# A change to a kernel

A Trainium2 kernel in Tile for eight cores. Each change is traced through the code before it is run; then its result is given, and at the end why.

## The inputs

From the reference program:

~~~python
kernel_name = 'mk_seq_postln_d2_jaxref_r8_34c032'
~~~

The reference program's inputs, by name, type and shape, before any split over the cores:

~~~text
L0_attn_hidden_states: bfloat16 [2, 512, 512]
L0_attn_Wq: bfloat16 [4096, 512]
L0_attn_bq: bfloat16 [4096]
L0_attn_Wk: bfloat16 [1024, 512]
L0_attn_bk: bfloat16 [1024]
L0_attn_Wv: bfloat16 [1024, 512]
L0_attn_bv: bfloat16 [1024]
L0_attn_Wo: bfloat16 [512, 4096]
L0_attn_M: bfloat16 [8, 128, 128]
L0_attn_z: bfloat16 [8, 128]
L0_ffn_w_gate: bfloat16 [1376, 512]
L0_ffn_w_up: bfloat16 [1376, 512]
L0_ffn_w_down: bfloat16 [512, 1376]
L1_attn_Wqkv: bfloat16 [512, 384]
L1_attn_bqkv: bfloat16 [384]
L1_attn_Wo: bfloat16 [128, 512]
L1_attn_bo: bfloat16 [512]
L1_ffn_w_gate: bfloat16 [1376, 512]
L1_ffn_w_up: bfloat16 [1376, 512]
L1_ffn_w_down: bfloat16 [512, 1376]
~~~

## The kernel

This version passes the check below.

~~~python
import concourse.bass as bass
from concourse import mybir
from concourse.masks import make_identity
A = mybir.AluOpType
AF = mybir.ActivationFunctionType
BF = mybir.dt.bfloat16
F32 = mybir.dt.float32
ALL = ("core_a", "core_b", "hbm")
TRUNC = 0.5 - 2.0**-16
MAGIC = 1.5 * 2.0**23
def input_shard_spec():
    return {
        "L0_attn_Wq": (ALL, None),
        "L0_attn_bq": (ALL,),
        "L0_attn_Wo": (None, ALL),
        "L0_attn_M": (ALL, None, None),
        "L0_attn_z": (ALL, None),
        "L0_ffn_w_gate": (ALL, None),
        "L0_ffn_w_up": (ALL, None),
        "L0_ffn_w_down": (ALL, None),
        "L1_ffn_w_gate": (ALL, None),
        "L1_ffn_w_up": (ALL, None),
        "L1_ffn_w_down": (ALL, None),
    }
def kernel(tc, ins, outs):
    nc = tc.nc
    V, S, G, T, SP = nc.vector, nc.scalar, nc.gpsimd, nc.tensor, nc.sync
    out = outs[0]
    with tc.sbuf_pool(name="sb", bufs=1) as sb, tc.psum_pool(
        name="tp", bufs=2
    ) as tpp, tc.psum_pool(name="acc", bufs=6) as accp:
        def tile(shape, dt, name):
            return sb.tile(shape, dt, name=name)
        def section(*sends):
            sems = [(tc.alloc_semaphore(s[0] + "_r"), tc.alloc_semaphore(s[0] + "_l")) for s in sends]
            done = {}
            for (rs, ls), s in zip(sems, sends):
                done[rs, 16] = [s[1]]
                done[ls, 16] = [s[3]]
            with tc.tile_critical(done=done):
                for (rs, ls), (name, dst, dst_ap, src, src_ap, kw) in zip(sems, sends):
                    G.remote_dma_broadcast_einops(dst_ap, src_ap, remote_sem=rs, local_sem=ls, **kw)
        def acc(name):
            return accp.tile([128, 512], F32, name=name, tag="acc")
        def tp():
            return tpp.tile([128, 1024], BF, name="tpt", tag="tp")
        def vcopy(o, i):
            V.tensor_copy(o, i)
        def scopy(o, i):
            S.activation(o, i, AF.Copy)
        xall = tile([128, 8, 512], BF, "xall")
        wq = tile([128, 512], BF, "wq")
        wo = tile([128, 4, 512], BF, "wo")
        m_sb = tile([128, 128], BF, "m_sb")
        z_sb = tile([128, 1], BF, "z_sb")
        bq_sb = tile([128, 1], BF, "bq_sb")
        wn = {}
        for layer in (0, 1):
            for nm in ("gate", "up"):
                wn[layer, nm] = tile([86, 2, 512], BF, f"w{layer}{nm}")
            wn[layer, "down"] = tile([64, 1376], BF, f"w{layer}down")
        wqkv = tile([128, 4, 384], BF, "wqkv")
        wo1 = tile([128, 512], BF, "wo1")
        bqk = tile([128, 2], BF, "bqk")
        bv = tile([128, 128], BF, "bv")
        bo = tile([128, 512], BF, "bo")
        xr = ins["L0_attn_hidden_states"][:, :, :].flatten_outer_dims().rearrange("(r p) c -> p r c", p=128)
        SP.dma_start(out=xall[:, 0:2, :], in_=xr[:, 0:2, :])
        S.dma_start(out=wq[:], in_=ins["L0_attn_Wq"][0:128, :])
        SP.dma_start(out=xall[:, 2:4, :], in_=xr[:, 2:4, :])
        S.dma_start(out=xall[:, 4:6, :], in_=xr[:, 4:6, :])
        SP.dma_start(out=xall[:, 6:8, :], in_=xr[:, 6:8, :])
        S.dma_start(out=bq_sb[:], in_=ins["L0_attn_bq"][0:128].unsqueeze(1))
        S.dma_start(out=z_sb[:], in_=ins["L0_attn_z"][:, :].rearrange("o d -> d o"))
        SP.dma_start(out=m_sb[:], in_=ins["L0_attn_M"][0])
        SP.dma_start(out=wo[:], in_=ins["L0_attn_Wo"][:, :].rearrange("(t p) c -> p t c", p=128))
        def load_ffn(layer):
            for nm in ("gate", "up"):
                SP.dma_start(out=wn[layer, nm][:], in_=ins[f"L{layer}_ffn_w_{nm}"][:, :].rearrange("(a p) c -> p a c", p=86))
            SP.dma_start(out=wn[layer, "down"][:], in_=ins[f"L{layer}_ffn_w_down"][:, :])
        load_ffn(0)
        WO = tile([128, 8, 512], BF, "WO")
        WGU = {}
        WD = {}
        for layer in (0, 1):
            for nm in ("gate", "up"):
                WGU[layer, nm] = tile([128, 4 * 1376 + 32], BF, f"W{layer}{nm}")
            WD[layer] = [tile([128, 8, 6, 64], BF, f"W{layer}downA"), tile([128, 8, 5, 64], BF, f"W{layer}downB")]
        KV = tile([128, 8, 256], BF, "KV")
        RT = tile([128, 8, 128], BF, "RT")
        OUT = tile([128, 8, 512], BF, "OUT")
        wjunk = tile([128, 16], BF, "wjunk")
        WJ = tile([128, 8, 16], BF, "WJ")
        zeros = tile([128, 512], BF, "zeros")
        V.memset(zeros[:], 0.0)
        G.memset(wjunk[:], 0.0)
        ident = tile([128, 128], BF, "ident")
        make_identity(nc, ident[:])
        mhalf = tile([128, 1], F32, "mhalf")
        dum = tile([128, 1], F32, "dum")
        V.memset(mhalf[:], -0.5)
        V.memset(dum[:], 0.0)
        with tc.manual_schedule():
            def table(f):
                S.activation(dum[:], dum[:], f)
            def warm(n):
                p = acc("warm")
                for _ in range(n):
                    T.matmul(p[:], zeros[:, 0:128], zeros[:], start=True, stop=True)
            table(AF.Exp)
            for layer in (0, 1):
                for nm in ("gate", "up"):
                    G.memset(WGU[layer, nm][:, 4 * 1376 :], 0.0)
            section(("warm", WJ, WJ[:], wjunk, wjunk[:], dict(repeat="R p f -> S p R f")))
            warm(8)
            def transpose4(src, dst, evac):
                p = tp()
                for k in range(4):
                    T.transpose(p[:, k * 128 : (k + 1) * 128], src[:, k * 128 : (k + 1) * 128], ident[:])
                evac(dst, p[:, 0:512])
            def prep_gu(layer, nm, evac):
                src = wn[layer, nm]
                p = tp()
                for k in range(4):
                    for a in range(2):
                        T.transpose(p[:, k * 172 + a * 86 : k * 172 + (a + 1) * 86],
                                    src[:, a, k * 128 : (k + 1) * 128], ident[0:86, 0:86])
                st = tile([128, 688], BF, f"s{layer}{nm}")
                evac(st[:], p[:, 0:688])
                dst = WGU[layer, nm]
                return (f"g{layer}{nm}", dst, dst[:, 0 : 4 * 1376].rearrange("p (k r j) -> p k r j", k=4, r=8), st, st[:],
                        dict(repeat="R p (k j) -> S p k R j", sizes={"k": 4}))
            def prep_d(layer, evac):
                src = wn[layer, "down"]
                p = tp()
                for c in range(11):
                    n = 128 if c < 10 else 96
                    T.transpose(p[0:n, c * 64 : (c + 1) * 64], src[:, c * 128 : c * 128 + n], ident[0:64, 0:64])
                sa = tile([128, 384], BF, f"s{layer}da")
                sb_ = tile([128, 320], BF, f"s{layer}db")
                G.memset(sb_[64:128, 256:320], 0.0)
                evac(sa[:], p[:, 0:384])
                evac(sb_[:, 0:256], p[:, 384:640])
                evac(sb_[0:96, 256:320], p[0:96, 640:704])
                return [(f"d{layer}{i}", w, w[:].rearrange("p r c j -> p r (c j)"), s, s[:], dict(repeat="R p f -> S p R f"))
                        for i, (w, s) in enumerate(zip(WD[layer], (sa, sb_)))]
            wqT = tile([128, 512], BF, "wqT")
            xT = tile([128, 4, 1024], BF, "xT")
            bqf = tile([128, 1], F32, "bqf")
            sig = tile([128, 1024], BF, "sig")
            def x_transpose(j, evac):
                p = tp()
                for k in range(4):
                    for a in range(2):
                        T.transpose(p[:, k * 256 + a * 128 : k * 256 + (a + 1) * 128],
                                    xall[:, 2 * j + a, k * 128 : (k + 1) * 128], ident[:])
                evac(xT[:, :, j * 256 : (j + 1) * 256], p[:].rearrange("p (k t) -> p k t", k=4))
            def q_half(half):
                pq = acc("pq")
                for k in range(4):
                    T.matmul(pq[:], wqT[:, k * 128 : (k + 1) * 128], xT[:, k, half * 512 : (half + 1) * 512],
                             start=(k == 0), stop=(k == 3))
                e = tile([128, 512], F32, f"e{half}")
                r = tile([128, 512], F32, f"r{half}")
                S.activation(e[:], pq[:], AF.Exp, bias=bqf[:])
                V.tensor_scalar(r[:], pq[:], bqf[:], 0.0, A.add, A.max)
                V.scalar_tensor_tensor(sig[:, half * 512 : (half + 1) * 512], e[:], 1.0, r[:], A.min, A.add)
            def num_half(half):
                pden = acc("pden")
                pn = acc("pn")
                for c in range(4):
                    T.matmul(pden[:, c : c + 1], sig[:, half * 512 + c * 128 : half * 512 + (c + 1) * 128], z_sb[:],
                             start=True, stop=True)
                for c in range(4):
                    T.matmul(pn[:, c * 128 : (c + 1) * 128], sig[:, half * 512 + c * 128 : half * 512 + (c + 1) * 128],
                             m_sb[:], start=True, stop=True)
                den = tile([128, 4], F32, f"den{half}")
                V.tensor_scalar(den[:], pden[:, 0:4], 1e-6, None, A.add)
                V.reciprocal(den[:], den[:])
                ret = tile([128, 4, 128], BF, f"ret{half}")
                V.tensor_tensor(ret[:], pn[:].rearrange("p (h e) -> p h e", h=4),
                                den[:].unsqueeze(2).broadcast_to((128, 4, 128)), A.mult)
                return ret
            retT = tile([128, 1024], BF, "retT")
            x_transpose(0, vcopy)
            transpose4(wq, wqT[:], scopy)
            x_transpose(1, vcopy)
            vcopy(bqf[:], bq_sb[:])
            q_half(0)
            x_transpose(2, scopy)
            x_transpose(3, scopy)
            q_half(1)
            ret0 = num_half(0)
            ret1 = num_half(1)
            pwo = acc("pwo")
            for t in range(4):
                for g in range(4):
                    T.matmul(pwo[:, t * 128 : (t + 1) * 128], wo[:, t, g * 128 : (g + 1) * 128], ident[:],
                             start=(g == 0), stop=(g == 3))
            woT = tile([128, 512], BF, "woT")
            scopy(woT[:], pwo[:])
            transpose4(ret0[:].rearrange("p h e -> p (h e)"), retT[:, 0:512], scopy)
            transpose4(ret1[:].rearrange("p h e -> p (h e)"), retT[:, 512:1024], vcopy)
            sends = [
                ("wo", WO, WO[:], woT, woT[:], dict(repeat="R p f -> S p R f")),
                ("a2a", RT, RT[:], retT, retT[:].rearrange("p (s t) -> p s t", s=8), dict(rearrange="R p S t -> S p R t")),
                prep_gu(0, "gate", scopy),
                prep_gu(0, "up", vcopy),
                *prep_d(0, scopy),
            ]
            section(*sends)
            pid = T.snap(T.partition_id())
            po = acc("po")
            T.matmul(po[:], ident[:], xall[:, bass.ds(pid, 1), :], start=True, stop=False)
            for h in range(8):
                T.matmul(po[:], RT[:, h, :], WO[:, h, :], start=False, stop=(h == 7))
            def layer_norm(y, name):
                st = tile([128, 6], F32, name + "st")
                mv = tile([128, 2], F32, name + "mv")
                rs = tile([128, 1], F32, name + "rs")
                xb = tile([128, 512], BF, name + "xb")
                V.bn_stats(st[:], y[:])
                V.bn_aggr(mv[:], st[:])
                V.tensor_scalar(rs[:], mv[:, 1:2], 1e-5, None, A.add)
                G.tensor_tensor(rs[:], rs[:], mhalf[:], A.pow)
                V.tensor_scalar(xb[:], y[:], mv[:, 0:1], rs[:], A.subtract, A.mult)
                return xb, mv, rs
            def residual(y, mv, rs, name):
                xf = tile([128, 512], F32, name)
                V.tensor_scalar(xf[:], y[:], mv[:, 0:1], rs[:], A.subtract, A.mult)
                return xf
            x1b, mv1, rs1 = layer_norm(po, "l0")
            table(AF.Silu)
            for t in (wn[1, "gate"], wn[1, "up"], wn[1, "down"], wqkv, wo1, bqk, bv, bo):
                V.memset(t[0:1, 0:1] if len(t.shape) == 2 else t[0:1, 0, 0:1], 0.0)
            load_ffn(1)
            SP.dma_start(out=wqkv[:], in_=ins["L1_attn_Wqkv"][:, :].rearrange("(t p) c -> p t c", p=128))
            SP.dma_start(out=bqk[:], in_=ins["L1_attn_bqkv"][0:256].rearrange("(a d) -> d a", d=128))
            SP.dma_start(out=bv[:], in_=ins["L1_attn_bqkv"][256:384].partition_broadcast(128))
            SP.dma_start(out=wo1[:], in_=ins["L1_attn_Wo"][:, :])
            SP.dma_start(out=bo[:], in_=ins["L1_attn_bo"][:].partition_broadcast(128))
            GROUPS = ((0, 2), (2, 5), (5, 8), (8, 11))
            def ffn(layer, xb, mid=None):
                xT = tile([128, 512], BF, f"xT{layer}")
                transpose4(xb, xT[:], vcopy)
                if mid is not None:
                    mid()
                inter = tile([128, 11, 128], BF, f"inter{layer}")
                qs = []
                def finish(g):
                    q, s, n, io = qs[g]
                    V.scalar_tensor_tensor(q[:, 0:n], s[:, 0:n], -TRUNC, q[:, 0:n], A.mult, A.add)
                    V.tensor_scalar(q[:, 0:n], q[:, 0:n], MAGIC, MAGIC + 127.0, A.add, A.min)
                    V.tensor_scalar(io, q[:, 0:n], MAGIC - 128.0, MAGIC, A.max, A.subtract)
                for g, (c0, c1) in enumerate(GROUPS):
                    n = 128 * (c1 - c0)
                    ps = {}
                    for nm in ("gate", "up"):
                        w = WGU[layer, nm]
                        p = ps[nm] = acc("p" + nm)
                        for c in range(c0, c1):
                            for k in range(4):
                                T.matmul(p[:, (c - c0) * 128 : (c - c0 + 1) * 128],
                                         w[:, k * 1376 + c * 128 : k * 1376 + (c + 1) * 128],
                                         xT[:, k * 128 : (k + 1) * 128], start=(k == 0), stop=(k == 3))
                    sg = tile([128, 384], F32, f"sg{g}")
                    S.activation(sg[:, 0:n], ps["gate"][:, 0:n], AF.Silu, scale=1.0 / 128 if layer == 0 else 1.0)
                    io = inter[:, c0:c1, :].rearrange("p c t -> p (c t)")
                    if layer == 1:
                        V.tensor_tensor(io, ps["up"][:, 0:n], sg[:, 0:n], A.mult)
                    else:
                        q = tile([128, 384], F32, f"q{g}")
                        s = tile([128, 384], F32, f"sn{g}")
                        V.tensor_tensor(q[:, 0:n], ps["up"][:, 0:n], sg[:, 0:n], A.mult)
                        S.activation(s[:, 0:n], q[:, 0:n], AF.Sign)
                        qs.append((q, s, n, io))
                        if g:
                            finish(g - 1)
                if layer == 0:
                    finish(len(GROUPS) - 1)
                pd = acc("pd")
                for c in range(11):
                    n = 128 if c < 10 else 96
                    w = WD[layer][0][0:n, :, c, :] if c < 6 else WD[layer][1][0:n, :, c - 6, :]
                    T.matmul(pd[:], inter[0:n, c, :], w, start=(c == 0), stop=(c == 10))
                return pd
            res = {}
            def mid0():
                res["x1f"] = residual(po, mv1, rs1, "x1f")
            pd = ffn(0, x1b, mid0)
            table(AF.Exp)
            sn = tile([128, 512], F32, "sn")
            dq = tile([128, 512], F32, "dq")
            y1 = tile([128, 512], F32, "y1")
            S.activation(sn[:], pd[:], AF.Sign)
            V.scalar_tensor_tensor(dq[:], sn[:], -TRUNC / 128, pd[:], A.mult, A.add)
            V.tensor_scalar(dq[:], dq[:], 128.0, MAGIC, A.mult, A.add)
            V.tensor_scalar(dq[:], dq[:], MAGIC + 127.0, MAGIC - 128.0, A.min, A.max)
            V.scalar_tensor_tensor(y1[:], dq[:], -MAGIC, res["x1f"][:], A.add, A.add)
            w1 = [prep_gu(1, "gate", scopy), prep_gu(1, "up", scopy), *prep_d(1, scopy)]
            section(w1[0])
            x2b, mv2, rs2 = layer_norm(y1, "l1")
            x2T = tile([128, 512], BF, "x2T")
            transpose4(x2b, x2T[:], vcopy)
            pk = acc("pk")
            for k in range(4):
                T.matmul(pk[:, 0:128], wqkv[:, k, 128:256], x2T[:, k * 128 : (k + 1) * 128], start=(k == 0), stop=(k == 3))
            pv = acc("pv")
            for k in range(4):
                T.matmul(pv[:, 0:128], x2T[:, k * 128 : (k + 1) * 128], wqkv[:, k, 256:384], start=(k == 0), stop=(k == 3))
            pqq = acc("pqq")
            for k in range(4):
                T.matmul(pqq[:, 0:128], wqkv[:, k, 0:128], x2T[:, k * 128 : (k + 1) * 128], start=(k == 0), stop=(k == 3))
            kv = tile([128, 256], BF, "kv")
            qT = tile([128, 128], BF, "qT")
            bqkf = tile([128, 2], F32, "bqkf")
            V.tensor_scalar(kv[:, 0:128], pk[:, 0:128], bqk[:, 1:2], None, A.add)
            V.tensor_tensor(kv[:, 128:256], pv[:, 0:128], bv[:], A.add)
            section(("kv", KV, KV[:], kv, kv[:], dict(repeat="R p f -> S p R f")), *w1[1:])
            V.tensor_scalar(qT[:], pqq[:, 0:128], bqk[:, 0:1], None, A.add)
            x2f = residual(y1, mv2, rs2, "x2f")
            xb2 = tile([128, 512], F32, "xb2")
            V.tensor_tensor(xb2[:], x2f[:], bo[:], A.add)
            base = T.snap((T.partition_id() // 4) * 4)
            psc = acc("psc")
            T.matmul(psc[:], qT[:], KV[:, bass.ds(base, 4), 0:128], start=True, stop=True)
            mx = tile([128, 1], F32, "mx")
            isq = 128.0**-0.5
            V.tensor_reduce(mx[:], psc[:], mybir.AxisListType.X, A.max)
            V.tensor_scalar(mx[:], mx[:], -isq, None, A.mult)
            P = tile([128, 512], BF, "P")
            rsum = tile([128, 1], F32, "rsum")
            S.activation(P[:], psc[:], AF.Exp, bias=mx[:], scale=isq, accum_out=rsum[:])
            table(AF.Silu)
            V.reciprocal(rsum[:], rsum[:])
            PT = tile([128, 512], BF, "PT")
            transpose4(P, PT[:], vcopy)
            pav = acc("pav")
            for k in range(4):
                T.matmul(pav[:, 0:128], KV[:, bass.ds(base + k, 1), 128:256], PT[:, k * 128 : (k + 1) * 128],
                         start=(k == 0), stop=(k == 3))
            oT = tile([128, 128], BF, "oT")
            vcopy(oT[:], pav[:, 0:128])
            pao = acc("pao")
            T.matmul(pao[:], oT[:], wo1[:], start=True, stop=True)
            y2 = tile([128, 512], F32, "y2")
            V.scalar_tensor_tensor(y2[:], pao[:], rsum[:], xb2[:], A.mult, A.add)
            x3b, mv3, rs3 = layer_norm(y2, "l2")
            def mid1():
                res["x3f"] = residual(y2, mv3, rs3, "x3f")
            pd = ffn(1, x3b, mid1)
            y3 = tile([128, 512], F32, "y3")
            V.tensor_tensor(y3[:], pd[:], res["x3f"][:], A.add)
            ob, _, _ = layer_norm(y3, "l3")
            section(("fin", OUT, OUT[:], ob, ob[:], dict(repeat="R p f -> S p R f")))
            of = out[:, :, :].flatten_outer_dims().rearrange("(r p) f -> p r f", p=128)
            SP.dma_start(out=of, in_=OUT[:])
~~~

## The check

Each version is built for the chip and then run in the instruction-level simulator with its race detector on. The run must end, and the outputs must be finite and agree with the reference within bounds. A version can fail by a data race, a semaphore race, a deadlock, NaN or inf, wrong values, a read of memory that it has not written, or a refusal by the build. The simulator fills memory that was never written with NaN and refuses most reads of bytes that still belong to an earlier tile. Tile gives a tile its slot at its first write; tiles of one tag take their slots in the order in which the code first writes them, while other ready work may be reordered; a deadlock over slots is found when the kernel is built.

## Change 1, to the kernel above

~~~diff
--- before.py
+++ after.py
@@ -31,15 +31,13 @@
     ) as tpp, tc.psum_pool(name="acc", bufs=6) as accp:
         def tile(shape, dt, name):
             return sb.tile(shape, dt, name=name)
-        def section(*sends):
-            sems = [(tc.alloc_semaphore(s[0] + "_r"), tc.alloc_semaphore(s[0] + "_l")) for s in sends]
-            done = {}
-            for (rs, ls), s in zip(sems, sends):
-                done[rs, 16] = [s[1]]
-                done[ls, 16] = [s[3]]
-            with tc.tile_critical(done=done):
-                for (rs, ls), (name, dst, dst_ap, src, src_ap, kw) in zip(sems, sends):
-                    G.remote_dma_broadcast_einops(dst_ap, src_ap, remote_sem=rs, local_sem=ls, **kw)
+        class Gathered:
+            def __init__(self, name, dst, dst_ap, src_ap, **kw):
+                self.dst = dst
+                self.sem = tc.alloc_semaphore(name)
+                G.remote_dma_broadcast_einops(dst_ap, src_ap, remote_sem=self.sem, **kw)
+            def wait(self, eng, sixteen):
+                eng.wait_ge(self.sem, sixteen, synchronizes=[eng.lower_ap(self.dst[:])])
         def acc(name):
             return accp.tile([128, 512], F32, name=name, tag="acc")
         def tp():
@@ -53,7 +51,7 @@
         wo = tile([128, 4, 512], BF, "wo")
         m_sb = tile([128, 128], BF, "m_sb")
         z_sb = tile([128, 1], BF, "z_sb")
-        bq_sb = tile([128, 1], BF, "bq_sb")
+        bq_sb = tile([2, 128], BF, "bq_sb")
         wn = {}
         for layer in (0, 1):
             for nm in ("gate", "up"):
@@ -64,14 +62,19 @@
         bqk = tile([128, 2], BF, "bqk")
         bv = tile([128, 128], BF, "bv")
         bo = tile([128, 512], BF, "bo")
+        zeros = tile([128, 512], BF, "zeros")
+        ones = tile([2, 512], BF, "ones")
+        V.memset(bq_sb[:], 1.0)
+        V.memset(zeros[:], 0.0)
+        V.memset(ones[:], 1.0)
         xr = ins["L0_attn_hidden_states"][:, :, :].flatten_outer_dims().rearrange("(r p) c -> p r c", p=128)
         SP.dma_start(out=xall[:, 0:2, :], in_=xr[:, 0:2, :])
-        S.dma_start(out=wq[:], in_=ins["L0_attn_Wq"][0:128, :])
+        SP.dma_start(out=wq[:], in_=ins["L0_attn_Wq"][0:128, :])
         SP.dma_start(out=xall[:, 2:4, :], in_=xr[:, 2:4, :])
         S.dma_start(out=xall[:, 4:6, :], in_=xr[:, 4:6, :])
         SP.dma_start(out=xall[:, 6:8, :], in_=xr[:, 6:8, :])
-        S.dma_start(out=bq_sb[:], in_=ins["L0_attn_bq"][0:128].unsqueeze(1))
-        S.dma_start(out=z_sb[:], in_=ins["L0_attn_z"][:, :].rearrange("o d -> d o"))
+        SP.dma_start(out=bq_sb[0:1, :], in_=ins["L0_attn_bq"][0:128].unsqueeze(0))
+        SP.dma_start(out=z_sb[:], in_=ins["L0_attn_z"][:, :].rearrange("o d -> d o"))
         SP.dma_start(out=m_sb[:], in_=ins["L0_attn_M"][0])
         SP.dma_start(out=wo[:], in_=ins["L0_attn_Wo"][:, :].rearrange("(t p) c -> p t c", p=128))
         def load_ffn(layer):
@@ -91,12 +94,14 @@
         OUT = tile([128, 8, 512], BF, "OUT")
         wjunk = tile([128, 16], BF, "wjunk")
         WJ = tile([128, 8, 16], BF, "WJ")
-        zeros = tile([128, 512], BF, "zeros")
-        V.memset(zeros[:], 0.0)
+        t16 = T.to_reg(16)
+        sp16 = SP.to_reg(16)
         G.memset(wjunk[:], 0.0)
         ident = tile([128, 128], BF, "ident")
         make_identity(nc, ident[:])
         mhalf = tile([128, 1], F32, "mhalf")
+        minus1 = tile([128, 1], F32, "minus1")
+        V.memset(minus1[:], -1.0)
         dum = tile([128, 1], F32, "dum")
         V.memset(mhalf[:], -0.5)
         V.memset(dum[:], 0.0)
@@ -111,8 +116,8 @@
             for layer in (0, 1):
                 for nm in ("gate", "up"):
                     G.memset(WGU[layer, nm][:, 4 * 1376 :], 0.0)
-            section(("warm", WJ, WJ[:], wjunk, wjunk[:], dict(repeat="R p f -> S p R f")))
-            warm(8)
+            Gathered("warm", WJ, WJ[:], wjunk[:], repeat="R p f -> S p R f")
+            warm(10)
             def transpose4(src, dst, evac):
                 p = tp()
                 for k in range(4):
@@ -128,8 +133,8 @@
                 st = tile([128, 688], BF, f"s{layer}{nm}")
                 evac(st[:], p[:, 0:688])
                 dst = WGU[layer, nm]
-                return (f"g{layer}{nm}", dst, dst[:, 0 : 4 * 1376].rearrange("p (k r j) -> p k r j", k=4, r=8), st, st[:],
-                        dict(repeat="R p (k j) -> S p k R j", sizes={"k": 4}))
+                return lambda: Gathered(f"g{layer}{nm}", dst, dst[:, 0 : 4 * 1376].rearrange("p (k r j) -> p k r j", k=4, r=8),
+                                        st[:], repeat="R p (k j) -> S p k R j", sizes={"k": 4})
             def prep_d(layer, evac):
                 src = wn[layer, "down"]
                 p = tp()
@@ -142,11 +147,11 @@
                 evac(sa[:], p[:, 0:384])
                 evac(sb_[:, 0:256], p[:, 384:640])
                 evac(sb_[0:96, 256:320], p[0:96, 640:704])
-                return [(f"d{layer}{i}", w, w[:].rearrange("p r c j -> p r (c j)"), s, s[:], dict(repeat="R p f -> S p R f"))
+                return [lambda i=i, w=w, s=s: Gathered(f"d{layer}{i}", w, w[:].rearrange("p r c j -> p r (c j)"), s[:],
+                                                       repeat="R p f -> S p R f")
                         for i, (w, s) in enumerate(zip(WD[layer], (sa, sb_)))]
             wqT = tile([128, 512], BF, "wqT")
             xT = tile([128, 4, 1024], BF, "xT")
-            bqf = tile([128, 1], F32, "bqf")
             sig = tile([128, 1024], BF, "sig")
             def x_transpose(j, evac):
                 p = tp()
@@ -157,14 +162,13 @@
                 evac(xT[:, :, j * 256 : (j + 1) * 256], p[:].rearrange("p (k t) -> p k t", k=4))
             def q_half(half):
                 pq = acc("pq")
+                T.matmul(pq[:], bq_sb[:], ones[:], start=True, stop=False)
                 for k in range(4):
                     T.matmul(pq[:], wqT[:, k * 128 : (k + 1) * 128], xT[:, k, half * 512 : (half + 1) * 512],
-                             start=(k == 0), stop=(k == 3))
+                             start=False, stop=(k == 3))
                 e = tile([128, 512], F32, f"e{half}")
-                r = tile([128, 512], F32, f"r{half}")
-                S.activation(e[:], pq[:], AF.Exp, bias=bqf[:])
-                V.tensor_scalar(r[:], pq[:], bqf[:], 0.0, A.add, A.max)
-                V.scalar_tensor_tensor(sig[:, half * 512 : (half + 1) * 512], e[:], 1.0, r[:], A.min, A.add)
+                S.activation(e[:], pq[:], AF.Exp, bias=minus1[:])
+                V.scalar_tensor_tensor(sig[:, half * 512 : (half + 1) * 512], e[:], 1.0, pq[:], A.min, A.max)
             def num_half(half):
                 pden = acc("pden")
                 pn = acc("pn")
@@ -178,17 +182,20 @@
                 V.tensor_scalar(den[:], pden[:, 0:4], 1e-6, None, A.add)
                 V.reciprocal(den[:], den[:])
                 ret = tile([128, 4, 128], BF, f"ret{half}")
-                V.tensor_tensor(ret[:], pn[:].rearrange("p (h e) -> p h e", h=4),
-                                den[:].unsqueeze(2).broadcast_to((128, 4, 128)), A.mult)
+                if half == 0:
+                    for c in range(4):
+                        S.activation(ret[:, c, :], pn[:, c * 128 : (c + 1) * 128], AF.Copy, scale=den[:, c : c + 1])
+                else:
+                    V.tensor_tensor(ret[:], pn[:].rearrange("p (h e) -> p h e", h=4),
+                                    den[:].unsqueeze(2).broadcast_to((128, 4, 128)), A.mult)
                 return ret
             retT = tile([128, 1024], BF, "retT")
             x_transpose(0, vcopy)
             transpose4(wq, wqT[:], scopy)
             x_transpose(1, vcopy)
-            vcopy(bqf[:], bq_sb[:])
+            x_transpose(2, scopy)
             q_half(0)
-            x_transpose(2, scopy)
-            x_transpose(3, scopy)
+            x_transpose(3, vcopy)
             q_half(1)
             ret0 = num_half(0)
             ret1 = num_half(1)
@@ -199,21 +206,23 @@
                              start=(g == 0), stop=(g == 3))
             woT = tile([128, 512], BF, "woT")
             scopy(woT[:], pwo[:])
-            transpose4(ret0[:].rearrange("p h e -> p (h e)"), retT[:, 0:512], scopy)
-            transpose4(ret1[:].rearrange("p h e -> p (h e)"), retT[:, 512:1024], vcopy)
-            sends = [
-                ("wo", WO, WO[:], woT, woT[:], dict(repeat="R p f -> S p R f")),
-                ("a2a", RT, RT[:], retT, retT[:].rearrange("p (s t) -> p s t", s=8), dict(rearrange="R p S t -> S p R t")),
-                prep_gu(0, "gate", scopy),
-                prep_gu(0, "up", vcopy),
-                *prep_d(0, scopy),
-            ]
-            section(*sends)
+            transpose4(ret0[:].rearrange("p h e -> p (h e)"), retT[:, 0:512], vcopy)
+            transpose4(ret1[:].rearrange("p h e -> p (h e)"), retT[:, 512:1024], scopy)
+            gWO = Gathered("wo", WO, WO[:], woT[:], repeat="R p f -> S p R f")
+            gRT = Gathered("a2a", RT, RT[:], retT[:].rearrange("p (s t) -> p s t", s=8), rearrange="R p S t -> S p R t")
+            arrivals = {}
+            for nm, evac in (("gate", scopy), ("up", vcopy)):
+                arrivals[0, nm] = prep_gu(0, nm, evac)()
+            arrivals[0, "down"] = [f() for f in prep_d(0, scopy)]
             pid = T.snap(T.partition_id())
+            base = T.snap((T.partition_id() // 4) * 4)
             po = acc("po")
             T.matmul(po[:], ident[:], xall[:, bass.ds(pid, 1), :], start=True, stop=False)
+            gWO.wait(T, t16)
+            gRT.wait(T, t16)
             for h in range(8):
                 T.matmul(po[:], RT[:, h, :], WO[:, h, :], start=False, stop=(h == 7))
+            warm(7)
             def layer_norm(y, name):
                 st = tile([128, 6], F32, name + "st")
                 mv = tile([128, 2], F32, name + "mv")
@@ -258,6 +267,8 @@
                     for nm in ("gate", "up"):
                         w = WGU[layer, nm]
                         p = ps[nm] = acc("p" + nm)
+                        if g == 0:
+                            arrivals[layer, nm].wait(T, t16)
                         for c in range(c0, c1):
                             for k in range(4):
                                 T.matmul(p[:, (c - c0) * 128 : (c - c0 + 1) * 128],
@@ -281,6 +292,8 @@
                 pd = acc("pd")
                 for c in range(11):
                     n = 128 if c < 10 else 96
+                    if c in (0, 6):
+                        arrivals[layer, "down"][c // 6].wait(T, t16)
                     w = WD[layer][0][0:n, :, c, :] if c < 6 else WD[layer][1][0:n, :, c - 6, :]
                     T.matmul(pd[:], inter[0:n, c, :], w, start=(c == 0), stop=(c == 10))
                 return pd
@@ -298,7 +311,7 @@
             V.tensor_scalar(dq[:], dq[:], MAGIC + 127.0, MAGIC - 128.0, A.min, A.max)
             V.scalar_tensor_tensor(y1[:], dq[:], -MAGIC, res["x1f"][:], A.add, A.add)
             w1 = [prep_gu(1, "gate", scopy), prep_gu(1, "up", scopy), *prep_d(1, scopy)]
-            section(w1[0])
+            arrivals[1, "gate"] = w1[0]()
             x2b, mv2, rs2 = layer_norm(y1, "l1")
             x2T = tile([128, 512], BF, "x2T")
             transpose4(x2b, x2T[:], vcopy)
@@ -316,12 +329,14 @@
             bqkf = tile([128, 2], F32, "bqkf")
             V.tensor_scalar(kv[:, 0:128], pk[:, 0:128], bqk[:, 1:2], None, A.add)
             V.tensor_tensor(kv[:, 128:256], pv[:, 0:128], bv[:], A.add)
-            section(("kv", KV, KV[:], kv, kv[:], dict(repeat="R p f -> S p R f")), *w1[1:])
+            gKV = Gathered("kv", KV, KV[:], kv[:], repeat="R p f -> S p R f")
+            arrivals[1, "up"] = w1[1]()
+            arrivals[1, "down"] = [f() for f in w1[2:]]
             V.tensor_scalar(qT[:], pqq[:, 0:128], bqk[:, 0:1], None, A.add)
             x2f = residual(y1, mv2, rs2, "x2f")
             xb2 = tile([128, 512], F32, "xb2")
             V.tensor_tensor(xb2[:], x2f[:], bo[:], A.add)
-            base = T.snap((T.partition_id() // 4) * 4)
+            gKV.wait(T, t16)
             psc = acc("psc")
             T.matmul(psc[:], qT[:], KV[:, bass.ds(base, 4), 0:128], start=True, stop=True)
             mx = tile([128, 1], F32, "mx")
@@ -345,6 +360,7 @@
             T.matmul(pao[:], oT[:], wo1[:], start=True, stop=True)
             y2 = tile([128, 512], F32, "y2")
             V.scalar_tensor_tensor(y2[:], pao[:], rsum[:], xb2[:], A.mult, A.add)
+            warm(7)
             x3b, mv3, rs3 = layer_norm(y2, "l2")
             def mid1():
                 res["x3f"] = residual(y2, mv3, rs3, "x3f")
@@ -352,6 +368,7 @@
             y3 = tile([128, 512], F32, "y3")
             V.tensor_tensor(y3[:], pd[:], res["x3f"][:], A.add)
             ob, _, _ = layer_norm(y3, "l3")
-            section(("fin", OUT, OUT[:], ob, ob[:], dict(repeat="R p f -> S p R f")))
+            gOUT = Gathered("fin", OUT, OUT[:], ob[:], repeat="R p f -> S p R f")
+            gOUT.wait(SP, sp16)
             of = out[:, :, :].flatten_outer_dims().rearrange("(r p) f -> p r f", p=128)
             SP.dma_start(out=of, in_=OUT[:])
~~~

### Trace

1. The diff, hunk by hunk.
   - `section` (two semaphores, a critical block, a `done` map) becomes class `Gathered`: one `remote_sem`, no `local_sem`, and an explicit `wait`.
   - `bq_sb` goes from [128,1] to [2,128].
   - New `ones` [2,512]; `zeros` moves up; memsets of `bq_sb`, `zeros`, `ones`.
   - Loads of `wq`, bias and `z_sb` move to the SP queue; the bias goes to row 0 only.
   - Registers `t16`, `sp16`; tile `minus1` = -1.
   - The warm send has no wait; `warm(10)`.
   - `prep_gu` and `prep_d` return callables.
   - `bqf` and `r{half}` go; `q_half` adds a K=2 matmul and changes its activation.
   - `num_half(0)` scales on ScalarE.
   - Order and engine of `x_transpose(2)`, `x_transpose(3)` and the ret evacuations change.
   - Sends become separate; waits for `gWO`, `gRT`, gate, up, down, `gKV`, `gOUT` appear; `warm(7)` appears twice; `base` moves earlier.

2. Bias arithmetic. `V.memset(bq_sb[:], 1.0)` fills both rows, then `bq_sb[0:1, :]` receives the 128 biases. Row 0 = bq, row 1 = 1. `T.matmul(pq[:], bq_sb[:], ones[:], start=True, stop=False)` has K=2, M=128, N=512 and gives bq+1 in every column. The four k matmuls have `start=False`, so pq = u+1 with u = Wq·x+bq. The old result was min(exp(u),1)+max(u,0). The new one is max(min(exp(pq-1),1), pq). For u=2: max(1,3)=3, old 1+2=3. For u=-1: max(0.368,0)=0.368, old 0.368+0. For u≤0, exp(u) ≥ u+1, so the maximum always selects exp(u). The functions are equal.

3. Is the memset ordered with the row load? Both name `bq_sb`, and Tile tracks the write-after-write pair. Shapes agree: `[0:128].unsqueeze(0)` is [1,128]. Row 1 is written by the memset before the matmul reads it, so nothing is left as NaN.

4. Does K=2 next to K=128 in one bank collide? The Trainium skill warns of TensorE writes from different row tiles into one bank × quadrant. The K=2 operands start at partition 0, and the K=128 matmul occupies all rows including that group. They are not disjoint row tiles that can run side by side, and the skill states that matmuls start and complete in program order. The first matmul clears the bits for all four quadrants (M=128) and the full 512 columns; the rest add.

5. Operand legality. `scalar_tensor_tensor(sig, e, 1.0, pq, A.min, A.max)` has one PSUM tensor, pq, and e in SBUF; the skill allows one. `bias=minus1[:]` is [128,1] F32, written by its memset before the manual block. In `num_half(0)`, `S.activation(ret[:, c, :], pn[...], AF.Copy, scale=den[:, c : c + 1])`: scale may be a per-partition pointer, and `den` is written on VectorE first. c=0 covers columns 0:128 and c=3 covers 384:512; every slice of ret is filled.

6. tp slots (2). Order: x0, wq, x1, x2, x3. Evacuations: V, S, V, S, V. x1 takes x0's slot, x2 takes wq's, x3 takes x1's. On VectorE the x3 copy follows sig0, which needs e0 from ScalarE, which follows the x2 copy. `q_half(0)` on TensorE needs xT columns 0:512, from x0 and x1, already evacuated. No cycle. Next come ret0, ret1, gate, up and down, each evacuated without any later TensorE wait.

7. acc slots (6). The first warm tile, pq, pq, pden, pn, pden: six. pn(1) takes the warm slot; a warm tile has no reader and is released when its matmuls end. pwo takes pq's, po the next. After po come warm, gate0, up0, gate1, up1: six with po. gate2 takes the freed warm slot. po is read last by `mid0`, before the first FFN group's VectorE work. Near the end: psc, pav, pao, warm, then the FFN pairs; pao is consumed by y2 before anything that waits for it. No slot deadlock is seen. Banks: 6+2=8, unchanged.

8. Do the waits cover every reader of gathered data? WO and RT: `gWO.wait(T, t16)` and `gRT.wait(T, t16)` precede the h loop, and only TensorE reads them. WGU: wait at `g == 0` for gate and up, then groups 1 to 3 follow on the same engine queue. WD: `c in (0, 6)` gives indices 0 and 1; c=0..5 read the A half, c=6..10 the B half. KV: waited before psc; pav's reads come later on TensorE. OUT: `gOUT.wait(SP, sp16)` precedes the SP store. All of layer 1's arrivals are assigned before `ffn(1, ...)`. Can weight loading move ahead of a wait? The skill says the pull-ahead passes in-flight matmuls; a wait in the instruction stream holds what follows it.

9. Semaphore counts. Each `Gathered` allocates its own semaphore and is used once. The former `done[rs, 16]` had the same threshold for the same broadcast, so 16 is still the full count. Each semaphore has at most one wait, at the full count, so no partial count can satisfy it and no other send shares it.

10. What replaces `local_sem`? It marked the source as read. Sources wjunk, woT, retT, s0gate, s0up, s0da, s0db, the layer 1 staging tiles, kv and l3xb each have their own name in a bufs=1 pool and are not rewritten after their send. No overwrite can race with the outgoing read. Whether the builder accepts a remote broadcast with no `local_sem` outside a critical block is not shown by the printed lines.

11. Destination first writes. WGU columns 5504:5536 are zeroed by GPSIMD, while the send writes 0:5504; chunk 10 at k=3 reads 5408:5536, so every byte has a writer. Other destinations are written only by the broadcast. No tile shares their slot, so a fast core writes into memory nobody is using.

12. The warm send is never waited for. WJ has no reader and its semaphore no waiter, so no read can be early. Whether the tail clears that semaphore in an order the detector accepts is not printed. It is issued at the very start, and this leaves only a residual risk.

13. Cross-core cycle? On GPSIMD the order is warm, wo, a2a, gate, up, down. Each needs evacuations that precede TensorE's first wait, since the prep transposes are traced before `gWO.wait`. In layer 1, the gate send follows layer 0 work; kv follows the `pow` for l1; up and down need their early preps and follow kv on GPSIMD. TensorE waits for KV after producing pk, pv and pqq. No core waits before issuing what its peers need.

14. Space. Removed: r0 and r1 at 2048 bytes each, and bqf. Added: ones at 1024 bytes, a wider bias row and minus1. The net falls.

15. `zeros` is written before `warm`; `base` uses only the partition id, so moving it is neutral. The moved loads of `wq` and `z_sb` keep their tiles and their Tile-tracked readers.

16. Weighing. The riskiest new accesses are TensorE's reads of remotely written tiles without the `done` map; `eng.wait_ge(self.sem, sixteen, synchronizes=[eng.lower_ap(self.dst[:])])` before each first read closes them. The remaining doubt is the builder's treatment of the local side and of the unwaited warm send. The forecast is a pass.

Verdict before the run: it passes the check (chance of passing: 75 in 100).

### Result

The version failed with a semaphore race.

~~~text
concourse.bass_interp.WorkerRaceCondition: Worker process crashed during simulation: 1 (exit code 1), 2 (exit code 1), 3 (exit code 1), 4 (exit code 1), 5 (exit code 1), 6 (exit code 1), 7 (exit code 1), 8 (exit code 1)
Worker 1 raised bass_rust.SemaphoreRace: Pool (I-1505) clears semaphore 101:warm from 16 to 0 but is not ordered after these increments of it, which may then land after it:
core 0 (I-174) (incremented it to 2)
core 1 (I-174) (incremented it to 4)
core 5 (I-174) (incremented it to 6)
core 7 (I-174) (incremented it to 8)
core 4 (I-174) (incremented it to 10)
core 6 (I-174) (incremented it to 12)
core 2 (I-174) (incremented it to 14)
core 3 (I-174) (incremented it to 16)
(The other workers' errors are in this exception's `raised`, and on stderr.)
~~~

## Trying a fix

Step 12 found it. Semaphore 101 is `warm`: eight cores' I-174 raise it to 16 by 2 each, and Pool I-1505 clears it with no wait between. A repair must wait for 16 on this core; SP already does so for `fin`.

~~~diff
--- before.py
+++ after.py
@@ -117,5 +117,5 @@
                 for nm in ("gate", "up"):
                     G.memset(WGU[layer, nm][:, 4 * 1376 :], 0.0)
-            Gathered("warm", WJ, WJ[:], wjunk[:], repeat="R p f -> S p R f")
+            gWarm = Gathered("warm", WJ, WJ[:], wjunk[:], repeat="R p f -> S p R f")
             warm(10)
             def transpose4(src, dst, evac):
@@ -370,4 +370,5 @@
             ob, _, _ = layer_norm(y3, "l3")
             gOUT = Gathered("fin", OUT, OUT[:], ob[:], repeat="R p f -> S p R f")
+            gWarm.wait(SP, sp16)
             gOUT.wait(SP, sp16)
             of = out[:, :, :].flatten_outer_dims().rearrange("(r p) f -> p r f", p=128)
~~~

The wait on SP counts all eight increments of 2, and the closing clear likely follows it, as it follows the other waits. Every core issues the warm send before any wait on a peer, so no cycle arises, and no space is added. Every other `Gathered` already has one wait for 16. The remaining risk is a second fault hidden behind this one, such as the missing local completion or a data race. Chance of passing: 82 in 100.

The patched version passed the check.

The pass confirms that the missing wait was the fault and that nothing else in the change fails this check; the patched version was not run on a chip. It cures the fault and gives up no part of the change, though the final store now also waits for a count that its data does not need. That the clear follows waits on SP was a guess, borne out by the pass. A wait on TensorE beside `gWO.wait(T, t16)` may be another place; it was not run.

## Why change 1 failed

The message states the rule: a clear must be ordered after every earlier increment of the semaphore, even where the count has already been reached. Before the change, `done[rs, 16] = [s[1]]` in the critical block announced the count, and Tile waits for every announced count by the end of the kernel. `tc.alloc_semaphore(name)` alone announces nothing.

On a chip only the checker objects: the send is issued near the start and the clear comes at the end, after later exchanges with all the cores, and no one reads `WJ`; no chip run is shown.

The trace in hindsight. Step 12 reached the place and let it go: "this leaves only a residual risk". It treated the absence of a reader as enough and left the clear as unprinted. The printed code pointed further: of the sends, `warm` alone has no `wait`, and the removed `done` map was what had accounted for its count.

Step 9 says each semaphore "has at most one wait"; the case turned on the one with zero, and the step did not list them. Step 13's "No core waits before issuing what its peers need" is also too broad: in layer 1 the gate and kv sends depend on work behind TensorE's layer 0 waits. The conclusion of no cycle stands, since peers issue the layer 0 sends first. Step 10's doubt over `local_sem` is answered by the patched version, which passes without one.

To carry over. When a helper that announced a semaphore's count is replaced by explicit waits, list every send against its wait. A broadcast whose data nobody reads still needs its full count waited for before the semaphore is cleared.
